# A change to a kernel

A Trainium2 kernel in Tile for eight cores. Each change is traced through the code before it is run; then its result is given, and at the end why.

## The inputs

From the reference program:

~~~python
kernel_name = 'mk_flamingo_gated_d1_seqx_r8_0db9f5'
~~~

The reference program's inputs, by name, type and shape, before any split over the cores:

~~~text
x: bfloat16 [32, 64, 512]
ctx_4096: bfloat16 [32, 64, 512]
g_xattn: bfloat16 [1]
g_ffn: bfloat16 [1]
L0_xattn_Wq: bfloat16 [512, 4096]
L0_xattn_Wk: bfloat16 [512, 512]
L0_xattn_Wv: bfloat16 [512, 512]
L0_xattn_Wo: bfloat16 [4096, 512]
L0_ffn_router_w: bfloat16 [512, 16]
L0_ffn_router_b: bfloat16 [16]
L0_ffn_router_bias: bfloat16 [16]
L0_ffn_ew1: bfloat16 [16, 512, 128]
L0_ffn_eb1: bfloat16 [16, 128]
L0_ffn_ew2: bfloat16 [16, 512, 128]
L0_ffn_eb2: bfloat16 [16, 128]
L0_ffn_ew3: bfloat16 [16, 128, 512]
L0_ffn_eb3: bfloat16 [16, 512]
L0_ffn_sw1: bfloat16 [512, 256]
L0_ffn_sb1: bfloat16 [256]
L0_ffn_sw2: bfloat16 [512, 256]
L0_ffn_sb2: bfloat16 [256]
L0_ffn_sw3: bfloat16 [256, 512]
L0_ffn_sb3: bfloat16 [512]
~~~

## The kernel

This version passes the check below.

~~~python
import math
from concourse import bass, mybir
from concourse.libnrt import (
    PhysicalAddress,
    get_dma_mask_from_physical,
    logical_to_physical_core_id,
)
from concourse.masks import make_identity
BF = mybir.dt.bfloat16
F32 = mybir.dt.float32
ALU = mybir.AluOpType
ACT = mybir.ActivationFunctionType
AX = mybir.AxisListType
D = 512
KT = 4
NB = 4
NG = 4
NH = 8
E = 16
EPS = 1e-5
SCALE = 1.0 / math.sqrt(128.0)
def input_shard_spec():
    ax = ("core_a", "core_b", "hbm")
    return {"x": (ax, None, None), "ctx_4096": (ax, None, None)}
def kernel(tc, ins, outs):
    nc = tc.nc
    ins = {n: v[tuple(slice(None) for _ in v.shape)] for n, v in ins.items()}
    x, ctx = ins["x"], ins["ctx_4096"]
    out = outs[0][:, :, :]
    xf = x.rearrange("(i b) s d -> i (b s) d", i=2)
    cf = ctx.rearrange("(i b) s d -> i (b s) d", i=2)
    outf = out.rearrange("(r i b) s d -> r i (b s) d", r=8, i=2)
    import contextlib
    with contextlib.ExitStack() as st:
        cp = st.enter_context(tc.sbuf_pool(name="const", bufs=1))
        wp = st.enter_context(tc.sbuf_pool(name="work", bufs=3))
        ps = st.enter_context(tc.psum_pool(name="ps", bufs=1))
        st.enter_context(tc.manual_schedule(engines={mybir.EngineType.SP}))
        nc.scalar.preload_act_table_set("exp_and_others")
        ident = cp.tile([128, 128], BF, name="ident")
        make_identity(nc, ident[:])
        mhalf = cp.tile([128, 2], F32, name="mhalf")
        nc.vector.memset(mhalf[:], -0.5)
        warm = cp.tile([128, D], BF, name="warm", tag="warm")
        nc.vector.memset(warm[:], 0.0)
        wps = ps.tile([128, D], F32, name="wps", tag="S", bufs=2)
        for _ in range(88):
            nc.tensor.matmul(wps[:, 0:64], warm[:, 0:128], warm[:, 0:64], start=True, stop=True)
        x_sb = cp.tile([128, 2, D], BF, name="x_sb")
        c_sb = cp.tile([128, 2, D], BF, name="c_sb")
        nc.sync.dma_start(out=x_sb[:, 0, :], in_=xf[0])
        nc.scalar.dma_start(out=x_sb[:, 1, :], in_=xf[1])
        nc.sync.dma_start(out=c_sb[:, 0, :], in_=cf[0])
        nc.scalar.dma_start(out=c_sb[:, 1, :], in_=cf[1])
        wk = cp.tile([128, KT, D], BF, name="wk", tag="wk")
        wv = cp.tile([128, KT, D], BF, name="wv")
        wq_d = ins["L0_xattn_Wq"].rearrange("(p k) n -> p k n", k=KT)
        wo_d = ins["L0_xattn_Wo"].rearrange("(g h p) n -> g p h n", g=NG, p=128)
        wqp = [cp.tile([128, 2, KT, NH * 128], BF, name=f"wq{j}", tag=f"wq{j}") for j in range(2)]
        wq = [wqp[g // 2][:, g % 2] for g in range(NG)]
        wo = [cp.tile([128, NH, D], BF, name=f"wo{g}", tag=f"wo{g}") for g in range(NG)]
        def load_q(g):
            nc.sync.dma_start(out=wq[g], in_=wq_d[:, :, g * 1024:(g + 1) * 1024])
        def load_o(g):
            nc.sync.dma_start(out=wo[g][:], in_=wo_d[g])
        nc.sync.dma_start(out=wk[:], in_=ins["L0_xattn_Wk"].rearrange("(p k) n -> p k n", k=KT))
        for z in range(2):
            nc.sync.dma_start(out=wq[0][:, :, z * 512:(z + 1) * 512], in_=wq_d[:, :, z * 512:(z + 1) * 512])
        nc.sync.dma_start(out=wv[:], in_=ins["L0_xattn_Wv"].rearrange("(p k) n -> p k n", k=KT))
        load_q(1)
        brow = cp.tile([128, 2, 128], BF, name="brow")
        nc.gpsimd.memset(brow[:], 0.0)
        nc.sync.dma_start(out=brow[0:16, 0, :], in_=ins["L0_ffn_eb1"])
        nc.sync.dma_start(out=brow[0:16, 1, :], in_=ins["L0_ffn_eb2"])
        srow = cp.tile([128, 2, 256], BF, name="srow")
        nc.gpsimd.memset(srow[:], 0.0)
        nc.sync.dma_start(out=srow[0:1, 0, :], in_=ins["L0_ffn_sb1"].unsqueeze(0))
        nc.sync.dma_start(out=srow[0:1, 1, :], in_=ins["L0_ffn_sb2"].unsqueeze(0))
        b3 = cp.tile([128, D], BF, name="b3")
        nc.gpsimd.memset(b3[:], 0.0)
        nc.sync.dma_start(out=b3[0:16, :], in_=ins["L0_ffn_eb3"])
        nc.sync.dma_start(out=b3[16:17, :], in_=ins["L0_ffn_sb3"].unsqueeze(0))
        rw = cp.tile([128, KT, E], BF, name="rw")
        nc.sync.dma_start(out=rw[:], in_=ins["L0_ffn_router_w"].rearrange("(p k) n -> p k n", k=KT))
        rbb = cp.tile([128, 2, E], BF, name="rbb")
        nc.gpsimd.memset(rbb[:], 0.0)
        nc.sync.dma_start(out=rbb[0:1, 0, :], in_=ins["L0_ffn_router_b"].unsqueeze(0))
        nc.sync.dma_start(out=rbb[:, 1, :], in_=ins["L0_ffn_router_bias"].partition_broadcast(128))
        gg = cp.tile([128, 2], BF, name="gg")
        nc.sync.dma_start(out=gg[:, 0:1], in_=ins["g_xattn"].partition_broadcast(128))
        nc.sync.dma_start(out=gg[:, 1:2], in_=ins["g_ffn"].partition_broadcast(128))
        for g in range(2, NG):
            load_q(g)
        for g in range(NG):
            load_o(g)
        sw1 = cp.tile([128, KT, 256], BF, name="sw1")
        sw2 = cp.tile([128, KT, 256], BF, name="sw2")
        sw3 = cp.tile([128, 2, D], BF, name="sw3")
        nc.sync.dma_start(out=sw1[:], in_=ins["L0_ffn_sw1"].rearrange("(p k) n -> p k n", k=KT))
        nc.sync.dma_start(out=sw2[:], in_=ins["L0_ffn_sw2"].rearrange("(p k) n -> p k n", k=KT))
        nc.sync.dma_start(out=sw3[:], in_=ins["L0_ffn_sw3"].rearrange("(a p) n -> p a n", p=128))
        ew = cp.tile([128, E, 3 * KT, 128], BF, name="ew")
        for q in range(4):
            es = slice(4 * q, 4 * q + 4)
            nc.sync.dma_start(out=ew[:, es, 0:KT, :], in_=ins["L0_ffn_ew1"][es].rearrange("e (p k) n -> p e k n", k=KT))
            nc.sync.dma_start(out=ew[:, es, KT:2 * KT, :], in_=ins["L0_ffn_ew2"][es].rearrange("e (p k) n -> p e k n", k=KT))
            nc.sync.dma_start(out=ew[:, es, 2 * KT:, :], in_=ins["L0_ffn_ew3"][es].rearrange("e p (k n) -> p e k n", k=KT))
        ewf = ew[:].rearrange("p e k n -> p (e k n)")
        NS, NX = 6, 2
        loop = [None]
        def sl_of(n):
            return bass.ds(loop[0], 1) if n == "i" else slice(n, n + 1)
        def ln_stats(srcs, tag):
            n = len(srcs)
            mv = wp.tile([128, n, 2], F32, name=f"mv{tag}")
            for i, s in enumerate(srcs):
                stt = wp.tile([128, 6], F32, name=f"bst{tag}{i}", tag="bst")
                nc.vector.bn_stats(out=stt[:], in_=s)
                nc.vector.bn_aggr(out=mv[:, i, :], in_=stt[:])
            return mv
        def ln_rstd(mv, n, tag):
            rs = wp.tile([128, n], F32, name=f"rs{tag}")
            nc.gpsimd.tensor_scalar_add(rs[:], mv[:, :, 1], EPS)
            nc.gpsimd.tensor_tensor(out=rs[:], in0=rs[:], in1=mhalf[:, 0:n], op=ALU.pow)
            return rs
        def ln_apply(src, dst, mv, rs, i):
            nc.vector.tensor_scalar(out=dst, in0=src, scalar1=mv[:, i, 0:1], scalar2=rs[:, i:i + 1], op0=ALU.subtract, op1=ALU.mult)
        hsT_all = cp.tile([128, KT, NB, 2, 64], BF, name="hsT_all")
        hsT = [hsT_all[:, :, :, z, :] for z in range(2)]
        def transpose_rows(src):
            pt = ps.tile([128, KT, 128], BF, name="pt", tag="T", bufs=2)
            sv = src.rearrange("p (c k) -> p k c", k=KT)
            for k in range(KT):
                nc.tensor.transpose(pt[:, k, :], sv[:, k, :], ident[:])
            return pt
        mvx = ln_stats([x_sb[:, i, :] for i in range(2)], "a")
        rsx = None
        for i in range(2):
            pt = transpose_rows(c_sb[:, i, :])
            (nc.scalar.copy if i == 0 else nc.vector.tensor_copy)(
                hsT[0][:, :, 2 * i:2 * i + 2], pt[:].rearrange("p k (b s) -> p k b s", b=2))
            if i == 0:
                rsx = ln_rstd(mvx, 2, "a")
        xns = []
        for i in range(2):
            xn = wp.tile([128, D], BF, name=f"xn{i}", tag="xn", bufs=2)
            ln_apply(x_sb[:, i, :], xn[:], mvx, rsx, i)
            xns.append(xn)
        for i in range(2):
            pt = transpose_rows(xns[i][:])
            (nc.vector.tensor_copy if i == 0 else nc.scalar.copy)(
                hsT[1][:, :, 2 * i:2 * i + 2], pt[:].rearrange("p k (b s) -> p k b s", b=2))
        kT = [cp.tile([128, NB, 128], BF, name=f"kT{g}") for g in range(NG)]
        vv = [cp.tile([128, D], BF, name=f"vv{b}") for b in range(NB)]
        qT = [[cp.tile([128, 2, NH, 64], BF, name=f"qT{g}_{t}", tag=f"qT{0 if (g, t) == (3, 0) else g}_{t}") for t in range(2)] for g in range(NG)]
        oT = [[cp.tile([128, NH, 128], BF, name=f"oT{g}_{t}") for t in range(2)] for g in range(NG)]
        def k_proj(g, part):
            pk = ps.tile([128, NB, 64], F32, name="pk", tag="Q", bufs=2)
            for k in range(KT):
                nc.tensor.matmul(pk[:], wk[:, k, g * 128:(g + 1) * 128], hsT[part][:, k], start=k == 0, stop=k == KT - 1)
            dst = kT[g][:, :, part * 64:part * 64 + 64]
            if g % 2 == 0:
                nc.vector.tensor_scalar_mul(dst, pk[:], SCALE)
            else:
                nc.scalar.activation(dst, pk[:], ACT.Copy, scale=SCALE)
        def v_proj(b):
            pk = ps.tile([128, D], F32, name="pk", tag="Q", bufs=2)
            for k in range(KT):
                nc.tensor.matmul(pk[:], hsT_all[:, k, b].rearrange("p z s -> p (z s)"), wv[:, k, :], start=k == 0, stop=k == KT - 1)
            nc.vector.tensor_copy(vv[b][:], pk[:])
        def q_proj(g, hp, on_dve=None, t=None):
            bs = slice(0, NB) if t is None else slice(2 * t, 2 * t + 2)
            nb = bs.stop - bs.start
            pq = ps.tile([128, 2, nb, 64], F32, name="pq", tag="Q", bufs=2)
            for hh in range(2):
                h = 2 * hp + hh
                for k in range(KT):
                    nc.tensor.matmul(pq[:, hh], wq[g][:, k, h * 128:(h + 1) * 128], hsT[1][:, k, bs], start=k == 0, stop=k == KT - 1)
            for z in ((0, 1) if t is None else (t,)):
                dst = qT[g][z][:, :, 2 * hp:2 * hp + 2, :].rearrange("p b h s -> p h b s")
                src = pq[:, :, 2 * z:2 * z + 2, :] if t is None else pq[:]
                (nc.vector.tensor_copy if (on_dve if on_dve is not None else z) else nc.scalar.copy)(dst, src)
        po = [ps.tile([128, D], F32, name=f"po{i}", tag="P", bufs=2) for i in range(2)]
        def o_proj(g, t, half):
            for h in range(4 * half, 4 * half + 4):
                nc.tensor.matmul(po[t][:], oT[g][t][:, h, :], wo[g][:, h, :], start=g == 0 and h == 0, stop=g == 3 and h == 7)
        def s_stage(g, b):
            s_ps = ps.tile([128, 4, 128], F32, name="s_ps", tag="S", bufs=2)
            for j in range(4):
                nc.tensor.matmul(s_ps[:, j, :], qT[g][b // 2][:, b % 2, 2 * j:2 * j + 2, :].rearrange("p h s -> p (h s)"), kT[g][:, b, :], start=True, stop=True)
            nm = wp.tile([128, 4], F32, name="nm", tag="nm")
            nc.vector.tensor_reduce(out=nm[:], in_=s_ps[:], axis=AX.X, op=ALU.max, negate=True)
            p_sb = wp.tile([128, 4, 128], BF, name="p_sb", tag="p_sb")
            sm = wp.tile([128, 4], F32, name="sm", tag="sm")
            for j in range(4):
                nc.scalar.activation(p_sb[:, j, :], s_ps[:, j, :], ACT.Exp, bias=nm[:, j:j + 1], scale=1.0, accum_out=sm[:, j:j + 1])
            return p_sb, sm
        def norm_stage(p_sb, sm):
            ri = wp.tile([128, 4], F32, name="ri", tag="ri")
            nc.vector.reciprocal(ri[:], sm[:])
            pn = wp.tile([128, 4, 128], BF, name="pn", tag="pn", bufs=3)
            nc.gpsimd.tensor_mul(pn[:], p_sb[:], ri[:].unsqueeze(2).to_broadcast([128, 4, 128]))
            return pn
        def t_stage(pn):
            t_ps = ps.tile([128, 4, 128], BF, name="t_ps", tag="T", bufs=2)
            for j in range(4):
                nc.tensor.transpose(t_ps[:, j, :], pn[:, j, :], ident[:])
            pT = wp.tile([128, 4, 128], BF, name="pT", tag="pT", bufs=2)
            nc.vector.tensor_copy(pT[:], t_ps[:])
            return pT
        def av_stage(g, b, pT, on_act=False, tag="T"):
            o_ps = ps.tile([128, NH, 64], F32, name="o_ps", tag=tag, bufs=2)
            nc.tensor.matmul(o_ps[:].rearrange("p h s -> p (h s)"), vv[b][:, g * 128:(g + 1) * 128], pT[:].rearrange("p j c -> p (j c)"), start=True, stop=True)
            (nc.scalar.copy if on_act else nc.vector.tensor_copy)(oT[g][b // 2][:, :, b % 2 * 64:b % 2 * 64 + 64], o_ps[:])
        x1 = cp.tile([128, 2, D], F32, name="x1")
        xT = cp.tile([128, 2, KT, 128], BF, name="xT")
        gT = cp.tile([128, 2, 128], BF, name="gT")
        tg = cp.tile([128, 2], F32, name="tg")
        tie_i = cp.tile([128, E], mybir.dt.int32, name="tie_i")
        rbias = cp.tile([128, E], F32, name="rbias")
        g8 = cp.tile([128, 2, 8], F32, name="g8")
        gate = cp.tile([128, 2, E + 1], BF, name="gate")
        tie_f = cp.tile([128, E], F32, name="tie_f")
        keyc = cp.tile([128, E], F32, name="keyc")
        kp = cp.tile([128, 1], F32, name="kp")
        kp_i = cp.tile([128, 1], mybir.dt.int32, name="kp_i")
        ones = cp.tile([128, 128], BF, name="ones")
        mask = cp.tile([128, 2, E], BF, name="mask")
        key = cp.tile([128, 2, 2, E], F32, name="key")
        k16 = cp.tile([128, 2, E], F32, name="k16")
        offs = cp.tile([128, 2, 32], mybir.dt.int32, name="offs")
        hot = cp.tile([128, 2, E], BF, name="hot")
        def gates():
            nc.gpsimd.iota(tie_i[:], pattern=[[1, E]], base=0, channel_multiplier=0)
            nc.vector.tensor_copy(tie_f[:], tie_i[:])
            nc.vector.tensor_scalar_add(keyc[:], tie_f[:], 1.0)
            nc.gpsimd.iota(kp_i[:], pattern=[[1, 1]], base=1, channel_multiplier=1)
            nc.vector.memset(kp[:], -1.0)
            nc.vector.tensor_copy(kp[0:16, :], kp_i[0:16, :])
            nc.gpsimd.memset(gT[:], 0.0)
            nc.gpsimd.memset(ones[:], 1.0)
            nc.scalar.activation(tg[:], gg[:], ACT.Exp, scale=2.0)
            nc.vector.tensor_scalar_add(tg[:], tg[:], 1.0)
            nc.vector.reciprocal(tg[:], tg[:])
            nc.vector.tensor_scalar(out=tg[:], in0=tg[:], scalar1=-2.0, scalar2=1.0, op0=ALU.mult, op1=ALU.add)
            nc.vector.scalar_tensor_tensor(out=rbias[:], in0=tie_f[:], scalar=-5e-7, in1=rbb[:, 1, :], op0=ALU.mult, op1=ALU.add)
            nc.vector.memset(g8[:], -1e30)
            nc.vector.memset(gate[:], 1.0)
        def chain(t, hold=(0, 0)):
            nc.vector.scalar_tensor_tensor(out=x1[:, t, :], in0=po[t][:], scalar=tg[:, 0:1], in1=x_sb[:, t, :], op0=ALU.mult, op1=ALU.add)
            yield
            mv = ln_stats([x1[:, t, :]], f"b{t}")
            yield
            rs = ln_rstd(mv, 1, f"b{t}")
            yield
            xn = wp.tile([128, D], BF, name=f"xm{t}", tag="xn", bufs=2)
            ln_apply(x1[:, t, :], xn[:], mv, rs, 0)
            yield
            for _ in range(hold[0]):
                yield
            pt = transpose_rows(xn[:])
            nc.vector.tensor_copy(xT[:, t], pt[:])
            yield
            lg_ps = ps.tile([128, E], F32, name="lg_ps", tag="T", bufs=2)
            for k in range(KT):
                nc.tensor.matmul(lg_ps[:], xT[:, t, k, :], rw[:, k, :], start=k == 0, stop=False)
            nc.tensor.matmul(lg_ps[:], ones[:], rbb[:, 0, :], start=False, stop=True)
            yield
            nlm = wp.tile([128, 1], F32, name="nlm", tag="nlm")
            nc.vector.tensor_reduce(out=nlm[:], in_=lg_ps[:], axis=AX.X, op=ALU.max, negate=True)
            pe_ = wp.tile([128, E], F32, name="pe_", tag="pe_")
            pse = wp.tile([128, 1], F32, name="pse", tag="pse")
            nc.scalar.activation(pe_[:], lg_ps[:], ACT.Exp, bias=nlm[:], scale=1.0, accum_out=pse[:])
            yield
            pri = wp.tile([128, 1], F32, name="pri", tag="pri")
            nc.vector.reciprocal(pri[:], pse[:])
            yield
            sc = wp.tile([128, E], F32, name="sc", tag="sc")
            nc.vector.scalar_tensor_tensor(out=sc[:], in0=pe_[:], scalar=pri[:], in1=rbias[:], op0=ALU.mult, op1=ALU.add)
            yield
            nc.vector.tensor_reduce(out=g8[:, t, 0:4], in_=sc[:].rearrange("p (a b) -> p a b", b=4), axis=AX.X, op=ALU.max)
            yield
            gs8 = wp.tile([128, 8], F32, name="gs8", tag="gs8")
            nc.vector.max(out=gs8[:], in_=g8[:, t, :])
            yield
            msk = wp.tile([128, 4], F32, name="msk", tag="msk")
            nc.vector.tensor_scalar(out=msk[:], in0=g8[:, t, 0:4], scalar1=gs8[:, 1:2], scalar2=1.0, op0=ALU.is_ge, op1=ALU.subtract)
            yield
            mg = wp.tile([128, E], F32, name="mg", tag="mg")
            nc.vector.scalar_tensor_tensor(
                out=mg[:].rearrange("p (a b) -> p a b", b=4),
                in0=msk[:].unsqueeze(2).to_broadcast([128, 4, 4]), scalar=1e30,
                in1=sc[:].rearrange("p (a b) -> p a b", b=4), op0=ALU.mult, op1=ALU.add)
            yield
            ms8 = wp.tile([128, 8], F32, name="ms8", tag="ms8")
            nc.vector.max(out=ms8[:], in_=mg[:])
            yield
            nc.vector.tensor_scalar(out=mask[:, t, :], in0=mg[:], scalar1=ms8[:, 1:2], scalar2=None, op0=ALU.is_ge)
            yield
            for _ in range(hold[1]):
                yield
            cnt = ps.tile([128, E], F32, name="cnt", tag="QT"[t], bufs=2)
            nc.tensor.matmul(cnt[:], ones[:], mask[:, t, :], start=True, stop=True)
            nc.vector.scalar_tensor_tensor(out=gate[:, t, 0:E], in0=mg[:], scalar=ms8[:, 1:2], in1=sc[:], op0=ALU.is_ge, op1=ALU.mult)
            yield
            nc.vector.scalar_tensor_tensor(out=key[:, t, 0, :], in0=cnt[:], scalar=0.5, in1=keyc[:], op0=ALU.is_ge, op1=ALU.mult)
            yield
            nc.vector.max(out=k16[:, t, 0:8], in_=key[:, t, 0, :])
            yield
            nc.vector.tensor_scalar(out=offs[:, t, 1:9], in0=k16[:, t, 0:8], scalar1=1.0, scalar2=1536.0, op0=ALU.max, op1=ALU.mult)
            if t == 1:
                nc.vector.tensor_tensor(out=offs[:, 1, 0:1], in0=k16[:, 0, NS:NS + 1], in1=k16[:, 1, NS:NS + 1], op=ALU.max)
            yield
            gate_T(t)
            nc.vector.tensor_scalar(out=hot[:, t, 0:8], in0=k16[:, t, 0:8], scalar1=kp[:], scalar2=None, op0=ALU.is_equal)
            nc.vector.tensor_copy(offs[:, t, 21:22], k16[:, t, NS:NS + 1])
            yield
        def more_slots(t):
            nc.vector.scalar_tensor_tensor(out=key[:, t, 1, :], in0=key[:, t, 0, :], scalar=k16[:, t, 7:8], in1=key[:, t, 0, :], op0=ALU.is_lt, op1=ALU.mult)
            nc.vector.max(out=k16[:, t, 8:16], in_=key[:, t, 1, :])
            nc.vector.tensor_scalar(out=offs[:, t, 9:1 + E], in0=k16[:, t, 8:16], scalar1=1.0, scalar2=1536.0, op0=ALU.max, op1=ALU.mult)
            nc.vector.tensor_copy(offs[:, t, 20:21], k16[:, t, NS + NX:NS + NX + 1])
            nc.vector.tensor_scalar(out=hot[:, t, 8:16], in0=k16[:, t, 8:16], scalar1=kp[:], scalar2=None, op0=ALU.is_equal)
        def gate_T(t):
            gT_ps = ps.tile([17, 128], BF, name="gT_ps", tag="QT"[t], bufs=2)
            nc.tensor.transpose(gT_ps[:], gate[:, t, :], ident[:])
            nc.vector.tensor_copy(gT[0:17, t, :], gT_ps[:])
        nh, htag = [0], ["hh"]
        def block(t, w1, w2, bias, gate_s, w3):
            nh[0] += 1
            hp = ps.tile([128, 2, 128], F32, name="hp", tag="Q" if nh[0] <= 2 else "QT"[nh[0] // 2 % 2], bufs=2)
            for j, w in ((1, w2), (0, w1)):
                for k in range(KT):
                    nc.tensor.matmul(hp[:, j, :], w(k), xT[:, t, k, :], start=k == 0, stop=k == KT - 1)
            g2 = wp.tile([128, 128], BF, name="g2", tag="g2", bufs=4)
            nc.scalar.activation(g2[:], hp[:, 1, :], ACT.Identity, bias=bias[2], scale=0.5 if gate_s is None else 1.0)
            th = wp.tile([128, 128], F32, name="th", tag="th", bufs=4)
            nc.scalar.activation(th[:], hp[:, 0, :], ACT.Tanh, bias=bias[0], scale=0.5)
            yield
            if gate_s is not None:
                h2 = g2
                g2 = wp.tile([128, 128], BF, name="g3", tag="g3", bufs=2)
                nc.vector.tensor_mul(g2[:], h2[:], gate_s)
                yield
            sl = wp.tile([128, 128], F32, name="sl", tag="sl", bufs=2)
            nc.vector.scalar_tensor_tensor(out=sl[:], in0=hp[:, 0, :], scalar=bias[1], in1=g2[:], op0=ALU.add, op1=ALU.mult)
            yield
            hh = wp.tile([128, 128], BF, name="hh", tag="hs" if gate_s is None else htag[0], bufs=4 if htag[0] == "hh" and gate_s is not None else 2)
            nc.vector.scalar_tensor_tensor(out=hh[:], in0=th[:], scalar=1.0, in1=sl[:], op0=ALU.add, op1=ALU.mult)
            yield (hh, w3)
        def shared_block(t, a):
            cs = slice(a * 128, a * 128 + 128)
            return block(t, lambda k: sw1[:, k, cs], lambda k: sw2[:, k, cs], [scol[:, j, a:a + 1] for j in range(3)], None, sw3[:, a, :])
        o1 = [{}, {}]
        def slot_block(t, n, gate_s, bc, z):
            o = o1[t][n] - 1536
            return block(
                t,
                lambda k: ewf[:, bass.ds(o + k * 128, 128)],
                lambda k: ewf[:, bass.ds(o + (KT + k) * 128, 128)],
                [bc[:, j, z:z + 1] for j in range(3)], gate_s, ewf[:, bass.ds(o + 2 * KT * 128, 512)])
        y = [None, None]
        def down(t, h, w3, first=False):
            nc.tensor.matmul(y[t][:], h, w3, start=first, stop=False)
        gsb = cp.tile([128, 2, NS, 128], BF, name="gsb", tag="wk")
        def gate_bc(t, ns, dst):
            gp = ps.tile([128, len(ns), 128], F32, name="gp", tag="S", bufs=2)
            for z, n in enumerate(ns):
                nc.tensor.matmul(gp[:, z, :], hot[:, t, sl_of(n)].to_broadcast([128, 128]), gT[:, t, :], start=True, stop=True)
            nc.scalar.activation(dst, gp[:], ACT.Copy, scale=0.5)
        bcol = [cp.tile([128, 3, NS], F32, name=f"bcol{t}") for t in range(2)]
        scol = cp.tile([128, 3, 2], F32, name="scol")
        def bias_cols(t, sl, n, dst):
            bp = ps.tile([128, 2, n], F32, name="bp", tag="S", bufs=2)
            for j in range(2):
                nc.tensor.matmul(bp[:, j, :], brow[:, j, :], hot[:, t, sl], start=True, stop=True)
            nc.scalar.activation(dst[:, 0, :], bp[:, 0, :], ACT.Copy, scale=0.5)
            nc.vector.tensor_copy(dst[:, 1:3, :], bp[:])
        def shared_cols():
            bp = ps.tile([128, 2, 2], F32, name="bp", tag="S", bufs=2)
            for j in range(2):
                for a in range(2):
                    nc.tensor.matmul(bp[:, j, a:a + 1], srow[:, j, a * 128:a * 128 + 128], ident[:, 0:1], start=True, stop=True)
            nc.scalar.activation(scol[:, 0, :], bp[:, 0, :], ACT.Copy, scale=0.5)
            nc.scalar.activation(scol[:, 2, :], bp[:, 1, :], ACT.Copy, scale=0.5)
            nc.vector.tensor_copy(scol[:, 1, :], bp[:, 0, :])
        def gates_bc(t):
            bias_cols(t, slice(0, NS), NS, bcol[t])
            for i in range(0, NS, 3):
                gate_bc(t, list(range(i, i + 3)), gsb[:, t, i:i + 3, :])
        why = "offsets are built from expert indices 0..15"
        PE_ = [mybir.EngineType.PE]
        def slot_regs(t, n0, n):
            _, v = nc.values_load_multi_w_load_instructions(
                offs[0:1, t, 1 + n0:1 + n0 + n], engines=PE_, min_val=1536, max_val=16 * 1536, skip_runtime_bounds_check_because=why)
            o1[t].update(zip(range(n0, n0 + n), v))
        def one_slot(t, n, gate_s, bc, z):
            htag[0] = "hx"
            *_, (h, w3) = slot_block(t, n, gate_s, bc, z)
            htag[0] = "hh"
            nc.tensor.matmul(y[t][:], h[:], w3, start=False, stop=True)
        def overflow_tile(t):
            more_slots(t)
            gx = wp.tile([128, NX, 128], BF, name="gx", tag="gx", bufs=1)
            bx = wp.tile([128, 3, NX], F32, name="bx", tag="bx", bufs=1)
            ns = list(range(NS, NS + NX))
            slot_regs(t, NS, NX)
            gate_bc(t, ns, gx[:])
            bias_cols(t, slice(NS, NS + NX), NX, bx)
            for z, n in enumerate(ns):
                one_slot(t, n, gx[:, z, :], bx, z)
            more = nc.values_load(offs[0:1, t, 20:21], min_val=0, max_val=16, skip_runtime_bounds_check_because=why)
            with tc.If(more > 0):
                with tc.For_i(NS + NX, E, 1) as i:
                    _, (o,) = nc.values_load_multi_w_load_instructions(
                        offs[0:1, t, bass.ds(i + 1, 1)], engines=PE_, min_val=1536, max_val=16 * 1536,
                        skip_runtime_bounds_check_because=why)
                    o1[t]["i"] = o
                    loop[0] = i
                    gs = wp.tile([128, 1, 128], BF, name="gs", tag="gs", bufs=1)
                    gate_bc(t, ["i"], gs[:])
                    bi = wp.tile([128, 3, 1], F32, name="bi", tag="bi", bufs=1)
                    bias_cols(t, bass.ds(i, 1), 1, bi)
                    one_slot(t, "i", gs[:, 0, :], bi, 0)
        def overflow():
            _, v = nc.values_load_multi_w_load_instructions(
                offs[0:1, 1, 0:1 + NS], min_val=0, max_val=16 * 1536, skip_runtime_bounds_check_because=why)
            o1[1] = dict(enumerate(nc.s_assert_within(r, min_val=1536, max_val=16 * 1536, skip_runtime_bounds_check_because=why) for r in v[1:]))
            with tc.If(v[0] > 0):
                for t in range(2):
                    live = nc.values_load(offs[0:1, t, 21:22], min_val=0, max_val=16, skip_runtime_bounds_check_because=why)
                    with tc.If(live > 0):
                        overflow_tile(t)
        res = [cp.tile([128, D], BF, name=f"res{t}", tag=("warm", "res1")[t]) for t in range(2)]
        rv = [cp.tile([128, 8, w], BF, name=f"rv{z}", tag=g) for z, (w, g) in enumerate(((D, "wq0"), (D // 2, "wq1"), (D // 2, "wo0")))]
        ccs = []
        def bias3(t, start=False):
            nc.tensor.matmul(y[t][:], gT[:, t, :], b3[:], start=start, stop=False)
        ready, n_down = [[], []], [0, 0]
        def down(t, final=False):
            h, w3 = ready[t].pop(0)
            nc.tensor.matmul(y[t][:], h[:], w3, start=n_down[t] == 0, stop=final)
            n_down[t] += 1
        def blk(t, b):
            g = b()
            next(g)
            if ready[t]:
                down(t)
            for r in g:
                if r is not None:
                    ready[t].append(r)
        def run(t, blocks, between, lag, last=False, drain=True, tail=()):
            cur = None
            def steps(g, n):
                for j, r in enumerate(g):
                    between(n, j)
                    if r is not None:
                        ready[t].append(r)
            for n, b in enumerate(blocks):
                g = b()
                next(g)
                while len(ready[t]) > lag:
                    down(t)
                if cur is not None:
                    steps(*cur)
                cur = (g, n)
            for f in tail:
                f()
            steps(*cur)
            while ready[t] and drain:
                down(t, last and len(ready[t]) == 1)
        def open_y(t):
            y[t] = ps.tile([128, D], F32, name=f"y{t}", tag="P", bufs=2)
        def finish_res(t):
            for hs in halves[t]:
                nc.vector.scalar_tensor_tensor(out=res[t][:, hs], in0=y[t][:, hs], scalar=tg[:, 1:2], in1=x1[:, t, hs], op0=ALU.mult, op1=ALU.add)
            nc.sync.dma_start(out=outf[0, t], in_=res[t][:])
        halves = [[slice(0, D)], [slice(0, D // 2), slice(D // 2, D)]]
        def send(t):
            if t == 0:
                ccs.append(st.enter_context(tc.collective(
                    replica_groups=[list(range(8))], shared_outs=[r[:] for r in rv], sems=3)))
            cc = ccs[0]
            for arm in tc.SwitchCoreId([mybir.EngineType.Pool, mybir.EngineType.SP]):
                rank = arm.logical % 8
                if rank == 0 and t == 0:
                    cc.wait_entry_barrier(synchronizes=[r[:] for r in rv])
                if rank != 0:
                    src = arm.pa.phys
                    dst = logical_to_physical_core_id(arm.logical - rank, arm.node_id_4, trn_type="TRN2")
                    mask = get_dma_mask_from_physical(src, dst)
                    pa = PhysicalAddress.from_phys(dst)
                    es = [e for e in range(16) if mask >> e & 1][:8]
                    m = sum(1 << e for e in es)
                for z, hs in enumerate(halves[t]):
                    sem, dstt = cc.sems[t + z], rv[t + z]
                    if rank == 0:
                        cc.wait_inc(sem, 7 * 8, acquire=[dstt[:]])
                        nc.sync.dma_start(out=outf[1:8, t].rearrange("r p d -> p r d")[:, :, hs], in_=dstt[:, 1:8, :])
                    else:
                        cc.remote_dma(dstt[:, rank, :], res[t][:, hs], remote_sem=sem, pid=pa.pnc, routing_id=pa.rid, dma_engine_mask=m)
        def O(g, t):
            return [lambda h=h: o_proj(g, t, h) for h in range(2)]
        def Q(g, ps_, t=None):
            return [lambda p=p: q_proj(g, p, t=t) for p in ps_]
        def V(*bs):
            return [lambda b=b: v_proj(b) for b in bs]
        units = [(g, 2 * t + b) for t in range(2) for g in range(NG) for b in range(2)]
        npump = [(0, 0)] * 10 + [(0, 2), (1, 0), (1, 1), (2, 3), (3, 4), (4, 0)]
        SH0 = [lambda a=a: blk(0, lambda: shared_block(0, a)) for a in range(2)]
        SL0 = [lambda n=n: blk(0, lambda: slot_block(0, n, gsb[:, 0, n, :], bcol[0], n)) for n in range(NS)]
        fills = [
            (Q(1, (1, 2)), V(0)), (Q(1, (3,)), Q(2, (0,)) + V(1)),
            (Q(2, (1,)), Q(2, (2,))), (Q(2, (3,)), Q(3, (0, 1), 0)),
            (Q(3, (2, 3), 0), O(0, 0)[:1]), ([], O(0, 0)[1:]),
            ([], O(1, 0)), (V(2), []),
            ([], O(2, 0)), (V(3), []),
            ([], O(3, 0)), (Q(3, (0, 1), 1), []),
            (Q(3, (2, 3), 1), O(0, 1)[:1]), ([], O(0, 1)[1:]),
            ([], O(1, 1)[:1] + SH0[:1]), ([], O(1, 1)[1:]),
        ]
        for part in range(2):
            for g in range(NG):
                k_proj(g, part)
        for hp in range(4):
            q_proj(0, hp, hp % 2 == 1)
        q_proj(1, 0)
        pns = {}
        side = chain(0)
        for u, (g, b) in enumerate(units):
            pre, post = fills[u]
            def pump(n):
                for _ in range(n):
                    next(side, None)
            if u == 13:
                open_y(0)
            if u >= 2 and not pre:
                pT = t_stage(pns[u - 2])
            sp = s_stage(g, b)
            for f in pre:
                f()
            if u >= 2 and pre:
                pT = t_stage(pns[u - 2])
            pump(npump[u][0])
            for f in post:
                f()
            if u >= 2:
                av_stage(*units[u - 2], pT, on_act=u >= 8 and (u % 2 == 0 or u >= 14), tag="TQ"[u >= 14])
            pns[u] = norm_stage(*sp)
            pump(npump[u][1])
            if u == 8:
                gates()
                shared_cols()
        ET = mybir.EngineType
        with tc.manual_schedule(engines={ET.PE, ET.Activation, ET.DVE}):
            w2, w3 = O(2, 1), O(3, 1)
            pT = t_stage(pns[14])
            SH0[1]()
            av_stage(*units[14], pT, on_act=True, tag="Q")
            pT = t_stage(pns[15])
            w2[0]()
            for _ in side:
                pass
            av_stage(*units[15], pT, tag="Q")
            w2[1]()
            for f in w3:
                f()
            slot_regs(0, 0, NS)
            gates_bc(0)
            bias3(0)
            c1 = chain(1)
            def pump(k):
                for _ in range(k):
                    next(c1, None)
            pump(3)
            open_y(1)
            plan = [[0, 0, 1], [0, 0, 1], [1, 1, 1], [2, 2, 2], [1, 1, 2], [1, 0, 0]]
            gens = []
            def start_shared():
                bias3(1, start=True)
                n_down[1] = 1
                for a in range(2):
                    gens.append(shared_block(1, a))
                    next(gens[-1])
                while ready[0]:
                    down(0)
            run(0, [lambda n=n: slot_block(0, n, gsb[:, 0, n, :], bcol[0], n) for n in range(NS)],
                lambda n, j: pump(plan[n][j]), 1, drain=False, tail=[start_shared])
            for g in gens:
                for r in g:
                    if r is not None:
                        ready[1].append(r)
                pump(3)
            for _ in c1:
                pass
        overflow()
        with tc.manual_schedule(engines={ET.PE, ET.Activation, ET.DVE}):
            down(0, True)
            gates_bc(1)
            finish_res(0)
            bias3(1)
        send(0)
        with tc.manual_schedule(engines={ET.PE, ET.Activation, ET.DVE}):
            run(1, [lambda n=n: slot_block(1, n, gsb[:, 1, n, :], bcol[1], n) for n in range(NS)],
                lambda n, j: None, 1, last=True)
            finish_res(1)
        send(1)
~~~

## The check

Each version is built for the chip and then run in the instruction-level simulator with its race detector on. The run must end, and the outputs must be finite and agree with the reference within bounds. A version can fail by a data race, a semaphore race, a deadlock, NaN or inf, wrong values, a read of memory that it has not written, or a refusal by the build. The simulator fills memory that was never written with NaN and refuses most reads of bytes that still belong to an earlier tile. Tile gives a tile its slot at its first write; tiles of one tag take their slots in the order in which the code first writes them, while other ready work may be reordered; a deadlock over slots is found when the kernel is built.

## Change 1, to the kernel above

~~~diff
--- before.py
+++ after.py
@@ -327,14 +327,15 @@
             nc.vector.tensor_copy(gT[0:17, t, :], gT_ps[:])
         nh, htag = [0], ["hh"]
         def block(t, w1, w2, bias, gate_s, w3):
-            nh[0] += 1
-            hp = ps.tile([128, 2, 128], F32, name="hp", tag="Q" if nh[0] <= 2 else "QT"[nh[0] // 2 % 2], bufs=2)
+            x_ = htag[0] == "hx"
+            nh[0] += not x_
+            hp = ps.tile([128, 2, 128], F32, name="hp", tag="T" if htag[0] == "hx" else "-QQTQQTQTQQ"[nh[0]] if nh[0] <= 10 else "QT"[nh[0] // 2 % 2], bufs=2)
             for j, w in ((1, w2), (0, w1)):
                 for k in range(KT):
                     nc.tensor.matmul(hp[:, j, :], w(k), xT[:, t, k, :], start=k == 0, stop=k == KT - 1)
-            g2 = wp.tile([128, 128], BF, name="g2", tag="g2", bufs=4)
+            g2 = wp.tile([128, 128], BF, name="g2", tag="g2x" if x_ else "g2", bufs=2 if x_ else 4)
             nc.scalar.activation(g2[:], hp[:, 1, :], ACT.Identity, bias=bias[2], scale=0.5 if gate_s is None else 1.0)
-            th = wp.tile([128, 128], F32, name="th", tag="th", bufs=4)
+            th = wp.tile([128, 128], F32, name="th", tag="thx" if x_ else "th", bufs=2 if x_ else 4)
             nc.scalar.activation(th[:], hp[:, 0, :], ACT.Tanh, bias=bias[0], scale=0.5)
             yield
             if gate_s is not None:
@@ -586,11 +587,6 @@
                     down(0)
             run(0, [lambda n=n: slot_block(0, n, gsb[:, 0, n, :], bcol[0], n) for n in range(NS)],
                 lambda n, j: pump(plan[n][j]), 1, drain=False, tail=[start_shared])
-            for g in gens:
-                for r in g:
-                    if r is not None:
-                        ready[1].append(r)
-                pump(3)
             for _ in c1:
                 pass
         overflow()
@@ -599,6 +595,10 @@
             gates_bc(1)
             finish_res(0)
             bias3(1)
+            for g in gens:
+                for r in g:
+                    if r is not None:
+                        ready[1].append(r)
         send(0)
         with tc.manual_schedule(engines={ET.PE, ET.Activation, ET.DVE}):
             run(1, [lambda n=n: slot_block(1, n, gsb[:, 1, n, :], bcol[1], n) for n in range(NS)],
~~~

### Trace

1. The diff in its order.
- Hunk 1, in `block`: adds `x_`. `nh[0]` no longer counts overflow slots. The PSUM tag of `hp` comes from the string "-QQTQQTQTQQ" for nh 1..10, is "T" in overflow, and keeps the old formula above 10. SBUF tags `g2x` and `thx` (2 bufs each) are added for overflow.
- Hunk 2: removes the loop that finishes `gens` (two shared blocks of t=1) and its `pump(3)` calls.
- Hunk 3: puts that loop after `bias3(1)`, past `overflow()`, without the pumps.

2. Block numbers. `SH0` gives nh=1,2; the slots of t=0 give 3..8; `start_shared` gives 9,10; the slots of t=1 give 11..16. Tags: 1 Q, 2 Q, 3 T, 4 Q, 5 Q, 6 T, 7 Q, 8 T, 9 Q, 10 Q. From `nh[0] // 2 % 2`: 11 T, 12 Q, 13 Q, 14 T, 15 T, 16 Q. The string has 11 characters, so index 10 is legal. `x_` is read at the first `next`, when `one_slot` has already set `htag[0] = "hx"`.

3. Can `run(0, ...)` deadlock over Q or T, two banks each? After three pumps chain(1) holds no PSUM of these tags.
- n=0: hp3 T. n=1: hp4 Q, then steps(0) frees hp3.
- n=2: hp5 Q, then steps(1) frees hp4 and the pump writes `pt` T, drained at once by the copy to `xT`.
- n=3: hp6 T, then steps(2) frees hp5; its pumps write `lg_ps` T beside hp6 and read it.
- n=4: hp7 Q; steps(3) frees hp6.
- n=5: hp8 T; steps(4) frees hp7 and writes `cnt` T beside hp8, read in the next chain step.
- tail: hp9 Q and hp10 Q find both Q banks free. steps(5) frees hp8.

Each new tile finds a bank whose last reader stands earlier in the fixed order. No cycle.

4. Does dropping the pumps lose chain(1) steps? The chain has 20 yields. Pumps: 3, then 1+1+3+6+4+1 = 16, so 19. The remaining step, `gate_T(1)` with `hot` and `offs[:, t, 21:22]`, is run by `for _ in c1: pass`, before `overflow()`. Its `gT_ps` takes T, where hp8 is already read. Closed. `bias3(1, start=True)` still precedes `gate_T(1)`, so it adds the zeros of the memset `gT`, and the later `bias3(1)` adds the real bias once.

5. What of the two shared blocks stays live across `overflow()`? hp9, hp10 (both Q banks), their `g2` (2 of 4) and `th` (2 of 4). Does overflow need any of these? Its `hp` is T, its tags are `g2x`, `thx`, `hx`; `gate_bc` and `bias_cols` use S. `g3` and `sl` are shared with ordinary blocks, but the deferred generators have not written `sl` yet, and those of slots 0..5 are consumed. In `one_slot` one block is exhausted before the next, so T frees too. This closes the slot deadlock that holding Q would otherwise invite.

6. After overflow: `gates_bc(1)` uses S, `finish_res(0)` reads y0, then the generators resume. Do they pick a wrong tag? `htag[0]` is "hh" again, `gate_s` is None, so `hh` gets "hs" with 2 bufs; the two earlier "hs" tiles were drained by `down(0)` in `start_shared`. Both `sl` writes have one PSUM input, `hp[:, 0, :]`, and SBUF `g2`, legal on VectorE.

7. `run(1)`: `ready[1]` holds two entries; n=0 writes hp11 T and drains one. hp12 and hp13 take Q, freed in the moved loop. hp14 follows in T, and hp15 takes the T bank of hp11, read in steps(0). hp16 Q follows hp12's release. `g2` and `th` rotate over 4 with at most two live. y1 gets the same terms: zero start, overflow, bias, two shared, six slots; the last carries `stop`. On the chip the earlier `stop=True` of overflow changes nothing, since the Trainium skill's PSUM page says `last_mm` acts like a plain accumulating matmul.

8. Space: `g2x` 2×256 plus `thx` 2×512 adds 1,536 bytes per partition. Const tiles sum to about 189,448 and work tiles to about 18,912, so 208,360 before and 209,896 after; rounding small tiles to 32 bytes adds about 1,150, giving about 211,050. The SBUF page gives about 208 KiB usable, 212,992. It fits by about 1.9 KB, unless hidden constants take more.

9. Weighing. The riskiest new access is the read of hp9/hp10 and `g2`, `th` after the conditional overflow code; it closes on `tag="T" if htag[0] == "hx"` with `g2x`/`thx`, which keep overflow off those slots. The narrow SBUF margin is the remaining doubt. The forecast is a pass.

Verdict before the run: it passes the check (chance of passing: 84 in 100).

### Result

The version passed the check.

## Why change 1 passed

A near version deadlocked:

~~~text
concourse.bass_interp.DeadlockException: Deadlock detected!
Tile lg_ps_1372 (needed by I-1373, InstMatmult from kernel.py::266) is waiting for a slot of tag 'T' of pool 'ps' (bufs=2); all of that tag's slots are held by hp_1342, hp_1355.
If the tiles on a line above must be live at the same time, raise bufs= for their tag or give some of them another tag.
Core 0, ins I-1374, InstMatmult from kernel.py::266 deadlocked waiting for instruction I-1373, InstMatmult from kernel.py::266 to start in instruction I-1374
Core 0, ins I-1375, InstMatmult from kernel.py::266 deadlocked waiting for instruction I-1374, InstMatmult from kernel.py::266 to start in instruction I-1375
[cut]
~~~

From that version to this one (the hunks that bear on the fault; 2 others are left out):

~~~diff
--- before.py
+++ after.py
@@ -107,5 +107,5 @@
             nc.sync.dma_start(out=ew[:, es, 2 * KT:, :], in_=ins["L0_ffn_ew3"][es].rearrange("e p (k n) -> p e k n", k=KT))
         ewf = ew[:].rearrange("p e k n -> p (e k n)")
-        NS, NX = 3, 2
+        NS, NX = 6, 2
         loop = [None]
         def sl_of(n):
@@ -328,12 +328,13 @@
         nh, htag = [0], ["hh"]
         def block(t, w1, w2, bias, gate_s, w3):
-            nh[0] += 1
-            hp = ps.tile([128, 2, 128], F32, name="hp", tag="Q" if nh[0] <= 2 else "QT"[nh[0] // 2 % 2], bufs=2)
+            x_ = htag[0] == "hx"
+            nh[0] += not x_
+            hp = ps.tile([128, 2, 128], F32, name="hp", tag="T" if htag[0] == "hx" else "-QQTQQTQTQQ"[nh[0]] if nh[0] <= 10 else "QT"[nh[0] // 2 % 2], bufs=2)
             for j, w in ((1, w2), (0, w1)):
                 for k in range(KT):
                     nc.tensor.matmul(hp[:, j, :], w(k), xT[:, t, k, :], start=k == 0, stop=k == KT - 1)
-            g2 = wp.tile([128, 128], BF, name="g2", tag="g2", bufs=4)
+            g2 = wp.tile([128, 128], BF, name="g2", tag="g2x" if x_ else "g2", bufs=2 if x_ else 4)
             nc.scalar.activation(g2[:], hp[:, 1, :], ACT.Identity, bias=bias[2], scale=0.5 if gate_s is None else 1.0)
-            th = wp.tile([128, 128], F32, name="th", tag="th", bufs=4)
+            th = wp.tile([128, 128], F32, name="th", tag="thx" if x_ else "th", bufs=2 if x_ else 4)
             nc.scalar.activation(th[:], hp[:, 0, :], ACT.Tanh, bias=bias[0], scale=0.5)
             yield
~~~

The riskiest point is the PSUM tag of `hp`. `start_shared` opens two blocks whose `hp` tiles are not read to the end until later, while `chain(1)` still needs tag T. Change 1 stretches that hold past `overflow()`. In `"-QQTQQTQTQQ"[nh[0]]`, blocks 9 and 10 both take Q, so they hold both Q slots and no T. Overflow blocks take T and do not count in `nh`. `lg_ps` is written in steps(2), beside `hp` of block 6 only. `cnt` is written beside block 8 only, and `gT_ps` after steps(5) has finished block 8.

The near version shows the opposite. With `NS, NX = 3, 2` and `"QT"[nh[0] // 2 % 2]`, the slots are blocks 3 to 5 and the shared blocks are 6 and 7. Both give 3 % 2 = 1, tag T. Five chain steps have run by then, and the sixth, `lg_ps`, comes in steps(2), after the tail. The message says all T slots are held by `hp_1342` and `hp_1355`, which must be blocks 6 and 7 (block 3, the only earlier `hp` in T, was read out in steps(0)); their last readers come later in the fixed order.

The rule comes from the message: a tile waits until a slot of its tag is free, and T has two.

On a chip. No chip run of this version is shown, and a pass in the simulator leaves that open.

The trace in hindsight. The forecast was right. Step 3 decided it by placing every `hp` against `pt`, `lg_ps` and `cnt`; step 5 covers the held Q slots.

Step 6 is false in "drained by `down(0)` in `start_shared`". The first `hs` tile is drained by `down` in the second `blk` call, the second by `run(0, ...)` at n=2. `start_shared` drains slots 3 and 4. Both `hs` buffers were free, so the conclusion stands.

The recounts hold: 20 chain steps, 19 pumped; 189,448 + 18,912 + 1,536 = 209,896 bytes. Step 8's rounding of small tiles and its worry about hidden constants were guesses; the pass settles that the version fits.

To carry over. When unfinished blocks are held longer or the block count changes, recompute each block's PSUM tag by number and check that the held tiles leave as many slots of every tag as the code run in between still needs.
